# A change to a kernel

A Trainium2 kernel in Tile for eight cores. Each change is traced through the code before it is run; then its result is given, and at the end why.

## The inputs

From the reference program:

~~~python
kernel_name = 'mk_adj_resnorm_d1_adj_r2_fb7ef5'
~~~

The reference program's inputs, by name, type and shape, before any split over the cores:

~~~text
x: bfloat16 [128, 128, 384]
adj: bfloat16 [128, 128, 128]
L0_gnn_Wl: bfloat16 [2, 384, 384]
L0_gnn_bl: bfloat16 [2, 384]
L0_gnn_Ws: bfloat16 [2, 384, 384]
L0_gnn_bs: bfloat16 [2, 384]
L0_gnn_Wr: bfloat16 [2, 384, 384]
L0_gnn_br: bfloat16 [2, 384]
L0_gnn_ln_w: bfloat16 [2, 384]
L0_gnn_ln_b: bfloat16 [2, 384]
~~~

## The kernel

This version passes the check below.

~~~python
import math
import concourse.bass as bass
import concourse.tile as tile
from concourse import mybir
from concourse.kernels.custom_comms.operand import get_peer_info
from concourse.libnrt import PhysicalAddress, logical_to_physical_core_id
AF = mybir.ActivationFunctionType
ALU = mybir.AluOpType
AX = mybir.AxisListType
F32 = mybir.dt.float32
BF16 = mybir.dt.bfloat16
NB = 16
G = 2
NG = NB // G
P = 128
D = 384
C = 3
L = 2
def input_shard_spec():
    return {
        "x": (("core_a", "core_b", "hbm"), None, None),
        "adj": (("core_a", "core_b", "hbm"), None, None),
    }
ORDER = [(0, 0), (1, 0), (2, 0)]
for _g in range(NG):
    ORDER.append((_g, 1))
    if _g + 3 < NG:
        ORDER.append((_g + 3, 0))
NU = len(ORDER)
PIECES = [
    [(0, 0, 2), (1, 0, 2)], [(2, 0, 2), (3, 0, 2)], [(4, 0, 2)],
    [(5, 0, 1)], [(5, 1, 1)], [(6, 0, 1)], [(6, 1, 1)], [(7, 0, 1)], [(7, 1, 1)],
]
KAPPA = 2.0 ** -16
ALPHA = KAPPA / math.sqrt(D * 1e-12)
def kernel(tc, ins, outs):
    nc = tc.nc
    x, adj = ins["x"], ins["adj"]
    out = outs[0]
    inv_t = 1.0 / math.sqrt(float(D))
    inv_sqrt_d = 1.0 / math.sqrt(float(D))
    ET = mybir.EngineType
    with (
        tc.sbuf_pool(name="const", bufs=1) as const,
        tc.sbuf_pool(name="work", bufs=2) as work,
        tc.psum_pool(name="pt", bufs=2) as pt,
        tc.psum_pool(name="pu", bufs=2) as pu,
        tc.psum_pool(name="ph", bufs=2) as ph,
        tc.psum_pool(name="pc", bufs=2) as pc,
    ):
        xs = [const.tile([P, G, D], BF16, name=f"x{g}") for g in range(NG)]
        adjs = [const.tile([P, G, P], BF16, name=f"adj{g}") for g in range(NG)]
        biasr = const.tile([P, L, 3, D], BF16, name="biasr")
        bcols = const.tile([P, 3, L, C], BF16, name="bcols")
        gcol_b = const.tile([P, C], BF16, name="gcol_b")
        bcol_b = const.tile([P, C], BF16, name="bcol_b")
        g2 = const.tile([P, D], BF16, name="g2")
        b2 = const.tile([P, D], BF16, name="b2")
        xg = x[:, :, :].rearrange("(b g) i d -> g i b d", g=NG)
        ag = adj[:, :, :].rearrange("(b g) i j -> g i b j", g=NG)
        W = [ins["L0_gnn_W" + t] for t in "lsr"]
        Bv = [ins["L0_gnn_b" + t] for t in "lsr"]
        wraw = {}
        def load_w(l, t, eng):
            wraw[l, t] = const.tile([P, C, D], BF16, name=f"wraw{l}_{t}")[:]
            eng.dma_start(out=wraw[l, t], in_=W[t][l].rearrange("(c p) d -> p c d", p=P))
        def big():
            return work.tile([P, G, D], BF16, name="big", bufs=8)
        def load_bias(l):
            for t in range(3):
                nc.sync.dma_start(
                    out=biasr[:, l, t, :], in_=Bv[t][l, :].unsqueeze(0).broadcast_to([P, D])
                )
        def load_x(g):
            nc.sync.dma_start(out=xs[g][:], in_=xg[g])
            nc.sync.dma_start(out=adjs[g][:], in_=ag[g])
        load_x(0)
        for t in (0, 2, 1):
            load_w(0, t, nc.sync)
        for t in range(3):
            nc.sync.dma_start(out=bcols[:, t], in_=Bv[t][:, :].rearrange("l (c p) -> p l c", p=P))
        load_x(1)
        load_bias(0)
        load_x(2)
        for t in (0, 2, 1):
            load_w(1, t, nc.sync)
        load_x(3)
        load_bias(1)
        nc.sync.dma_start(out=gcol_b[:], in_=ins["L0_gnn_ln_w"][0, :].rearrange("(c p) -> p c", p=P))
        nc.sync.dma_start(out=bcol_b[:], in_=ins["L0_gnn_ln_b"][0, :].rearrange("(c p) -> p c", p=P))
        load_x(4)
        nc.sync.dma_start(out=g2[:], in_=ins["L0_gnn_ln_w"][1, :].unsqueeze(0).broadcast_to([P, D]))
        nc.sync.dma_start(out=b2[:], in_=ins["L0_gnn_ln_b"][1, :].unsqueeze(0).broadcast_to([P, D]))
        for g in range(5, NG):
            load_x(g)
        onesb = const.tile([P, P], BF16, name="onesb")
        nc.vector.memset(onesb[:], 1.0)
        ident = const.tile([P, P], BF16, name="ident")
        nc.gpsimd.affine_select(
            out=ident[:], in_=onesb[:], compare_op=ALU.is_equal, fill=0.0,
            base=0, pattern=[[-1, P]], channel_multiplier=1,
        )
        mhalf = const.tile([P, G], F32, name="mhalf")
        nc.vector.memset(mhalf[:], -0.5)
        onef = const.tile([P, 1], F32, name="onef")
        nc.vector.memset(onef[:], 1.0)
        notfirst = const.tile([P, 1], F32, name="notfirst")
        nc.gpsimd.affine_select(
            out=notfirst[:], in_=onef[:], compare_op=ALU.is_gt, fill=0.0,
            base=0, pattern=[[0, 1]], channel_multiplier=1,
        )
        zc = const.tile([P, 2], BF16, name="zc")
        zf = const.tile([P, 2], F32, name="zf")
        nc.vector.memset(zf[:], KAPPA * 1e-10)
        nc.vector.tensor_copy(out=zc[:, 0:1], in_=zf[:, 0:1])
        nc.vector.tensor_copy(out=zf[:, 1:2], in_=zc[:, 0:1])
        nc.vector.tensor_tensor(out=zc[:, 1:2], in0=zf[:, 0:1], in1=zf[:, 1:2], op=ALU.subtract)
        H = [const.tile([P, 2, D + 1], BF16, name=f"H{k}") for k in range(4)]
        for h in H:
            nc.vector.memset(h[:, :, D:D + 1], KAPPA)
        gcol = const.tile([P, C], F32, name="gcol")
        bcol = const.tile([P, C], F32, name="bcol")
        bsum = const.tile([P, L * 3], F32, name="bsum")
        recv = {
            (g, b0): const.tile([P, 7, nb, D], BF16, name=f"recv{g}_{b0}")
            for piece in PIECES for g, b0, nb in piece
        }
        def bias_sums():
            ps = pc.tile([P, D + 1], F32, name="cp")[:, :L * 3]
            for c in range(C):
                nc.tensor.matmul(
                    ps, lhsT=onesb[:], rhs=bcols[:, :, :, c].rearrange("p t l -> p (t l)"),
                    start=(c == 0), stop=(c == C - 1), skip_group_check=True,
                )
            nc.vector.tensor_scalar(
                out=bsum[:], in0=ps, scalar1=1.0 / D, scalar2=None, op0=ALU.mult
            )
        def prep_bias_dve(l):
            for t in range(3):
                k = t * L + l
                yield nc.vector.tensor_scalar(
                    out=biasr[:, l, t, :], in0=biasr[:, l, t, :],
                    scalar1=bsum[:, k:k + 1], scalar2=ALPHA, op0=ALU.subtract, op1=ALU.mult,
                )
            yield nc.vector.tensor_copy(out=biasr[0:1, l, 0, :], in_=biasr[0:1, l, 1, :])
        wT = [[const.tile([P, C, D], BF16, name=f"wT{l}_{t}") for t in range(3)] for l in range(L)]
        nmean = const.tile([P, L, 3, C], F32, name="nmean")
        wsums = {}
        def weight_sums(l, ts):
            if l not in wsums:
                ps = pc.tile([P, D + 1], F32, name="cp") if l == 0 else pu.tile([P, G * P], F32, name="u")
                wsums[l] = ps[:, :9].rearrange("p (t c) -> p t c", t=3)
            for t in ts:
                for c in range(C):
                    for ec in range(C):
                        nc.tensor.matmul(
                            wsums[l][:, t, c:c + 1], lhsT=wraw[l, t][:, ec, c * P:(c + 1) * P],
                            rhs=onesb[:, 0:1], start=(ec == 0), stop=(ec == C - 1),
                            skip_group_check=True,
                        )
        def weight_means(l, t0, t1):
            nc.vector.tensor_scalar(
                out=nmean[:, l, t0:t1], in0=wsums[l][:, t0:t1], scalar1=-ALPHA / D, scalar2=None,
                op0=ALU.mult,
            )
        def prep_w(l, t, c, eng):
            ps = pt.tile([P, 8 * P], BF16, name="tr")[:, :D]
            for ec in range(C):
                nc.tensor.transpose(
                    ps[:, ec * P:(ec + 1) * P], wraw[l, t][:, ec, c * P:(c + 1) * P], ident[:]
                )
            if eng is nc.scalar:
                eng.activation(
                    wT[l][t][:, c, :], ps, AF.Identity, scale=ALPHA, bias=nmean[:, l, t, c:c + 1]
                )
            else:
                eng.tensor_scalar(
                    out=wT[l][t][:, c, :], in0=ps, scalar1=ALPHA, scalar2=nmean[:, l, t, c:c + 1],
                    op0=ALU.mult, op1=ALU.add,
                )
        adj3 = [const.tile([P, G, 3, P], BF16, name=f"adj3_{g}") for g in range(NG)]
        nts = {}
        class Front:
            def __init__(self, u):
                self.g, self.l = ORDER[u]
            def transposes(self):
                g, l = self.g, self.l
                src = xs[g] if l == 0 else nts[g]
                self.tr = pt.tile([P, 8 * P], BF16, name="tr")[:].rearrange("p (k i) -> p k i", k=8)
                for c in range(C):
                    for b in range(G):
                        nc.tensor.transpose(
                            self.tr[:, c * G + b, :], src[:, b, c * P:(c + 1) * P], ident[:]
                        )
                if l == 0:
                    for b in range(G):
                        nc.tensor.transpose(self.tr[:, C * G + b, :], adjs[g][:, b, :], ident[:])
            def evacuate(self):
                g, l = self.g, self.l
                self.hT = work.tile([P, C, G, P], BF16, name="hT", bufs=3)
                if l == 0:
                    nc.scalar.copy(self.hT[:].rearrange("p c b i -> p (c b) i"), self.tr[:, :C * G])
                    at = work.tile([P, G, P], BF16, name="adjT")
                    nc.scalar.copy(at[:], self.tr[:, C * G:])
                    for t, (op, cm) in enumerate(
                        [(ALU.is_gt, 1), (ALU.is_equal, 1), (ALU.is_gt, -1)]
                    ):
                        nc.gpsimd.affine_select(
                            out=adj3[g][:, :, t, :], in_=at[:], compare_op=op, fill=0.0, base=0,
                            pattern=[[0, G], [-cm, P]], channel_multiplier=cm,
                        )
                else:
                    for c in range(C):
                        nc.scalar.activation(
                            self.hT[:, c], self.tr[:, c * G:(c + 1) * G], AF.Relu,
                            scale=gcol[:, c:c + 1], bias=bcol[:, c:c + 1],
                        )
            def scores(self):
                self.u = pu.tile([P, G * P], F32, name="u")[:].rearrange("p (b i) -> p b i", b=G)
                for b in range(G):
                    for c in range(C):
                        nc.tensor.matmul(
                            self.u[:, b, :], lhsT=self.hT[:, c, b, :], rhs=self.hT[:, c, b, :],
                            start=(b == 0 and c == 0), stop=(c == C - 1), skip_group_check=True,
                        )
            def rowmax(self):
                negm = work.tile([P, G], F32, name="negm")
                nc.vector.tensor_reduce(
                    out=negm[:], in_=self.u, axis=AX.X, op=ALU.max, negate=True
                )
                self.dm = work.tile([P, G, P], BF16, name="dm")
                nc.vector.tensor_tensor(
                    out=self.dm[:], in0=ident[:].unsqueeze(1).broadcast_to([P, G, P]),
                    in1=negm[:].unsqueeze(2).broadcast_to([P, G, P]), op=ALU.mult,
                )
            def submax(self):
                nc.tensor.matmul(
                    self.u, lhsT=onesb[:], rhs=self.dm[:], start=False, stop=True,
                    skip_group_check=True,
                )
            def exp(self):
                self.et = work.tile([P, G, P], BF16, name="et")
                nc.scalar.activation(self.et[:], self.u, AF.Exp, scale=inv_t)
            def mask(self):
                self.dl = work.tile([P, G, 3, P], BF16, name="dl")
                nc.vector.tensor_tensor(
                    out=self.dl[:], in0=self.et[:].unsqueeze(2).broadcast_to([P, G, 3, P]),
                    in1=adj3[self.g][:], op=ALU.mult,
                )
            def diag(self):
                self.dg = pu.tile([P, G * P], F32, name="u")[:].rearrange("p (b i) -> p b i", b=G)
                nc.tensor.matmul(
                    self.dg, lhsT=onesb[:], rhs=self.dl[:, :, 1, :], start=True, stop=True
                )
            def diag_sb(self):
                self.db = work.tile([P, G, P], BF16, name="db")
                nc.scalar.copy(self.db[:], self.dg)
            def own_state(self):
                self.hs = work.tile([P, C, G, P], BF16, name="hs")
                nc.vector.tensor_tensor(
                    out=self.hs[:], in0=self.hT[:],
                    in1=self.db[:].unsqueeze(1).broadcast_to([P, C, G, P]), op=ALU.mult,
                )
                nc.vector.tensor_copy(out=self.dl[0:1, :, 0, :], in_=self.db[0:1, :, :])
        fronts = {}
        hps, cps, sss, rr, t2s, ys, sums, sqs = {}, {}, {}, {}, {}, {}, {}, {}
        def unit(s):
            return s // G, s % G, ORDER[s // G][0], ORDER[s // G][1]
        def states(s):
            u, b, g, l = unit(s)
            f = fronts[u]
            for e, t in enumerate((0, 2)):
                hp = ph.tile([P, D], F32, name="hp")
                for c in range(C):
                    nc.tensor.matmul(
                        hp[:], lhsT=f.hT[:, c, b, :], rhs=wT[l][t][:, c, :],
                        start=(c == 0), stop=(c == C - 1),
                    )
                hps[s, e] = hp
        def states_sb(s):
            u, b, g, l = unit(s)
            h = H[s % len(H)]
            nc.vector.scalar_tensor_tensor(
                out=h[:, 0, :D], in0=hps.pop((s, 0))[:], scalar=notfirst[:], in1=biasr[:, l, 0, :],
                op0=ALU.mult, op1=ALU.add,
            )
            nc.vector.tensor_tensor(
                out=h[:, 1, :D], in0=hps.pop((s, 1))[:], in1=biasr[:, l, 2, :], op=ALU.add
            )
        def context(s):
            u, b, g, l = unit(s)
            f, h = fronts[u], H[s % len(H)]
            cp = cps[s] = pc.tile([P, D + 1], F32, name="cp")
            for c in range(C):
                nc.tensor.matmul(
                    cp[:, :D], lhsT=f.hs[:, c, b, :], rhs=wT[l][1][:, c, :],
                    start=(c == 0), stop=False, skip_group_check=True,
                )
            for e, t in enumerate((0, 2)):
                nc.tensor.matmul(
                    cp[:], lhsT=f.dl[:, b, t, :], rhs=h[:, e, :], start=False, stop=False,
                    skip_group_check=True,
                )
            for k in range(2):
                nc.tensor.matmul(
                    cp[:, D:D + 1], lhsT=f.et[:, b, :], rhs=zc[:, k:k + 1], start=False, stop=(k == 1),
                    skip_group_check=True,
                )
        def square(s):
            ss = work.tile([P, 1], F32, name="ss", bufs=4)
            junk = work.tile([P, D + 1], BF16, name="junk1")
            nc.scalar.activation(junk[:], cps[s][:], AF.Square, scale=inv_sqrt_d, accum_out=ss[:])
            r = rr[s] = work.tile([P, 1], F32, name="r", bufs=4)
            nc.gpsimd.tensor_tensor(out=r[:], in0=ss[:], in1=mhalf[:, 0:1], op=ALU.pow)
        def normed1(s):
            u, b, g, l = unit(s)
            if b == 0:
                nts[g] = big()
            nc.scalar.activation(
                nts[g][:, b, :], cps.pop(s)[:, :D], AF.Identity, scale=rr.pop(s)[:]
            )
        def normed2(s):
            t0 = work.tile([P, D], BF16, name="t0")
            nc.scalar.activation(t0[:], cps.pop(s)[:, :D], AF.Identity, scale=rr.pop(s)[:])
            t1 = work.tile([P, D], BF16, name="t1")
            nc.gpsimd.tensor_tensor(out=t1[:], in0=t0[:], in1=g2[:], op=ALU.mult)
            t2s[s] = t1
        def shifted(s):
            t1, t2 = t2s[s], work.tile([P, D], BF16, name="t2", bufs=3)
            nc.gpsimd.tensor_tensor(out=t2[:], in0=t1[:], in1=b2[:], op=ALU.add)
            t2s[s] = t2
        def normed2_act(s):
            t0 = t2s[s] = work.tile([P, D], BF16, name="t0")
            nc.scalar.activation(t0[:], cps.pop(s)[:, :D], AF.Identity, scale=rr.pop(s)[:])
        def affine_dve(s):
            t0, t2 = t2s[s], work.tile([P, D], BF16, name="t2", bufs=3)
            nc.vector.tensor_tensor(out=t2[:], in0=t0[:], in1=g2[:], op=ALU.mult)
            nc.vector.tensor_tensor(out=t2[:], in0=t2[:], in1=b2[:], op=ALU.add)
            t2s[s] = t2
        def normed2_dve(s):
            t1 = work.tile([P, D], BF16, name="t1")
            nc.vector.scalar_tensor_tensor(
                out=t1[:], in0=cps.pop(s)[:, :D], scalar=rr.pop(s)[:], in1=g2[:],
                op0=ALU.mult, op1=ALU.mult,
            )
            t2 = t2s[s] = work.tile([P, D], BF16, name="t2", bufs=3)
            nc.vector.tensor_tensor(out=t2[:], in0=t1[:], in1=b2[:], op=ALU.add)
        def residual(s):
            u, b, g, l = unit(s)
            if b == 0:
                ys[g] = big()
                sums[g] = work.tile([P, G], F32, name="sums")
                sqs[g] = work.tile([P, G], F32, name="sqs")
            nc.vector.scalar_tensor_tensor(
                out=ys[g][:, b, :], in0=t2s.pop(s)[:], scalar=0.0, in1=xs[g][:, b, :],
                op0=ALU.max, op1=ALU.add, accum_out=sums[g][:, b:b + 1],
            )
        def residual_sq(s):
            u, b, g, l = unit(s)
            junk = work.tile([P, D], BF16, name="junk")
            nc.scalar.activation(
                junk[:], ys[g][:, b, :], AF.Square, scale=inv_sqrt_d, accum_out=sqs[g][:, b:b + 1]
            )
        stat = {}
        def stats(g, b0, nb):
            sm, sq = sums[g][:, b0:b0 + nb], sqs[g][:, b0:b0 + nb]
            mu = work.tile([P, G], F32, name="mu")[:, :nb]
            v = work.tile([P, G], F32, name="v")[:, :nb]
            rs = work.tile([P, G], F32, name="rs")[:, :nb]
            nc.vector.tensor_scalar(out=mu, in0=sm, scalar1=1.0 / D, scalar2=None, op0=ALU.mult)
            nc.vector.scalar_tensor_tensor(
                out=v, in0=sm, scalar=-1.0 / (D * D), in1=sm, op0=ALU.mult, op1=ALU.mult
            )
            nc.vector.tensor_tensor(out=v, in0=v, in1=sq, op=ALU.add)
            nc.vector.tensor_scalar(
                out=v, in0=v, scalar1=0.0, scalar2=1e-5, op0=ALU.max, op1=ALU.add
            )
            nc.gpsimd.tensor_tensor(out=rs, in0=v, in1=mhalf[:, :nb], op=ALU.pow)
            stat[g, b0] = mu, rs
        o_rows = out[:, :, :].rearrange("(k g) p f -> g p k f", g=NG)
        o_cols = out[:, :, :].rearrange("(r b g) p f -> g b p r f", b=G, g=NG)
        def result(g, b0, nb):
            mu, rs = stat.pop((g, b0))
            for b in range(nb):
                nc.vector.tensor_scalar(
                    out=xs[g][:, b0 + b, :], in0=ys[g][:, b0 + b, :],
                    scalar1=mu[:, b:b + 1], scalar2=rs[:, b:b + 1],
                    op0=ALU.subtract, op1=ALU.mult,
                )
            nc.sync.dma_start(out=o_rows[g][:, b0:b0 + nb], in_=xs[g][:, b0:b0 + nb])
        def exchange(cc, k):
            local = cc.sems[0]
            for arm in tc.SwitchCoreId([ET.Pool, ET.SP], n=128):
                base = arm.logical - arm.logical % 8
                me = arm.logical % 8
                pa = [
                    PhysicalAddress.from_phys(
                        logical_to_physical_core_id(base + r, arm.node_id_4), node_id=arm.node_id_4
                    )
                    for r in range(8)
                ]
                peers = [get_peer_info(p, pa[0]) for p in pa]
                counts = [bin(q.peer_dma_mask).count("1") for q in peers]
                if me == 0:
                    cc.wait_inc(
                        cc.sems[k], sum(counts[1:]) * len(PIECES[k]),
                        acquire=[recv[g, b0][:] for g, b0, _ in PIECES[k]],
                    )
                    for g, b0, nb in PIECES[k]:
                        if nb == G:
                            nc.sync.dma_start(
                                out=o_rows[g][:, G:], in_=recv[g, b0][:].rearrange("p r b f -> p (r b) f")
                            )
                        else:
                            nc.sync.dma_start(out=o_cols[g][b0][:, 1:], in_=recv[g, b0][:, :, 0])
                    continue
                for g, b0, nb in PIECES[k]:
                    q = peers[me]
                    cc.remote_dma(
                        recv[g, b0][:, me - 1], xs[g][:, b0:b0 + nb], remote_sem=cc.sems[k],
                        pid=q.peer_pid, routing_id=q.peer_routing_id,
                        dma_engine_mask=q.peer_dma_mask, local_sem=local,
                    )
                if k == len(PIECES) - 1:
                    cc.wait_inc(
                        local, counts[me] * sum(len(p) for p in PIECES),
                        acquire_for_writing=[t[:] for t in xs], block_collective=True,
                    )
        NS = NU * G
        plan = {}
        def at(s, phase, fn):
            plan.setdefault((s, phase), []).append(fn)
        for u in range(NU):
            f = fronts[u] = Front(u)
            s0 = u * G
            late = 1 if u in (3, NU - 1) else 0
            if s0 - 5 >= 0:
                at(s0 - 5 + 2 * late, "pe_y", f.transposes)
            if s0 - 4 >= 0:
                at(s0 - 4 + 2 * late, "act_front", f.evacuate)
            if s0 - 3 >= 0:
                at(s0 - 3 + late, "pe_y" if late else "pe_x", f.scores)
                at(s0 - 3 + 2 * late, "dve_first" if late else "dve_front", f.rowmax)
            if s0 - 2 >= 0:
                at(s0 - 2 + late, "pe_x", f.submax)
                at(s0 - 2 + late, "act_front", f.exp)
                at(s0 - 2 + late, "dve_front", f.mask)
            if s0 - 1 >= 0:
                at(s0 - 1, "pe_y" if late else "pe_x", f.diag)
                at(s0 - 1 + late, "act_yq" if late else "act_front", f.diag_sb)
                at(s0 - 1 + late, "dve_own" if late else "dve_front", f.own_state)
        for s in range(NS):
            u, b, g, l = unit(s)
            at(s + 1, "act_sq", lambda s=s: square(s))
            if l == 0:
                at(s + 1, "act_n", lambda s=s: normed1(s))
            elif s < NS - 3:
                at(s + 1, "act_n", lambda s=s: normed2(s))
                at(s + 2, "pool_t", lambda s=s: shifted(s))
                at(s + 2, "dve_fin", lambda s=s: residual(s))
                at(s + 3, "act_yq", lambda s=s: residual_sq(s))
            else:
                if s < NS - 1:
                    at(s + 1, "act_n", lambda s=s: normed2_act(s))
                    at(s + 2, "dve_own", lambda s=s: affine_dve(s))
                else:
                    at(s + 2, "dve_own", lambda s=s: normed2_dve(s))
                at(s + 2, "dve_own", lambda s=s: residual(s))
                at(s + 3, "act_yq", lambda s=s: residual_sq(s))
        for k, piece in enumerate(PIECES):
            for g, b0, nb in piece:
                s = ORDER.index((g, 1)) * G + b0 + nb - 1
                a = b = 3
                at(s + a, "dve_stat", lambda a=(g, b0, nb): stats(*a))
                at(s + b, "dve_out", lambda a=(g, b0, nb): result(*a))
            at(s + b + 1, "exchange", k)
        at(0, "pe_y", lambda: weight_sums(1, (0, 1, 2)))
        at(1, "dve_first", lambda: weight_means(1, 0, 3))
        todo = [(t, c) for t in (0, 2, 1) for c in range(C)]
        for n, ((t, c), s) in enumerate(zip(todo, [1, 1, 2, 2, 3, 3, 4, 4, 5])):
            at(s, "w", lambda n=n, t=t, c=c: prep_w(1, t, c, nc.vector if n % 2 else nc.scalar))
        def late_consts():
            list(prep_bias_dve(1))
            nc.vector.tensor_copy(out=gcol[:], in_=gcol_b[:])
            nc.vector.tensor_copy(out=bcol[:], in_=bcol_b[:])
        at(2, "dve_late", late_consts)
        def start():
            f, f1 = fronts[0], fronts[1]
            warm = ph.tile([P, D], F32, name="hp")
            for _ in range(8):
                nc.tensor.matmul(
                    warm[:], lhsT=onesb[:], rhs=onesb[:].unsqueeze(1).broadcast_to([P, C, P]),
                    start=True, stop=True,
                )
            V, A = nc.vector, nc.scalar
            f.transposes()
            f.evacuate()
            weight_sums(0, (0,))
            weight_means(0, 0, 1)
            prep_w(0, 0, 0, V)
            prep_w(0, 0, 1, A)
            f.scores()
            prep_w(0, 0, 2, V)
            weight_sums(0, (2,))
            weight_means(0, 2, 3)
            f.rowmax()
            prep_w(0, 2, 0, A)
            f.submax()
            prep_w(0, 2, 1, V)
            f.exp()
            prep_w(0, 2, 2, A)
            f.mask()
            bias_sums()
            list(prep_bias_dve(0))
            states(0)
            weight_sums(0, (1,))
            weight_means(0, 1, 2)
            f.diag()
            f.diag_sb()
            prep_w(0, 1, 0, V)
            states_sb(0)
            prep_w(0, 1, 1, A)
            f.own_state()
            f1.transposes()
            f1.evacuate()
            prep_w(0, 1, 2, V)
            f1.scores()
            f1.rowmax()
            fronts[2].transposes()
        with tc.collective(
            replica_groups=[list(range(8))], shared_outs=[r[:] for r in recv.values()], sems=len(PIECES)
        ) as cc, tc.manual_schedule(engines={ET.PE, ET.Activation, ET.DVE, ET.Pool}):
            start()
            for s in range(NS + 8):
                def run(*phases):
                    for p in phases:
                        for fn in plan.pop((s, p), []):
                            fn()
                if s + 1 < NS:
                    states(s + 1)
                run("dve_first", "act_sq")
                for k in plan.pop((s, "exchange"), []):
                    exchange(cc, k)
                run("pool_t", "act_yq")
                run("dve_own")
                if s + 1 < NS:
                    states_sb(s + 1)
                run("dve_stat", "pe_x", "act_front", "act_n", "dve_front", "dve_fin")
                run("act_late", "dve_late", "dve_out")
                if s < NS:
                    context(s)
                run("w", "pe_y")
                if s == 7:
                    cc.wait_entry_barrier(synchronizes=[])
        assert not plan, plan.keys()
~~~

## The check

Each version is built for the chip and then run in the instruction-level simulator with its race detector on. The run must end, and the outputs must be finite and agree with the reference within bounds. A version can fail by a data race, a semaphore race, a deadlock, NaN or inf, wrong values, a read of memory that it has not written, or a refusal by the build. The simulator fills memory that was never written with NaN and refuses most reads of bytes that still belong to an earlier tile. Tile gives a tile its slot at its first write; tiles of one tag take their slots in the order in which the code first writes them, while other ready work may be reordered; a deadlock over slots is found when the kernel is built. The race detector takes semaphore waits and drains, with what follows from them, as order. Queue order serves between TensorE's matmuls and transposes, except in the row-tile case below; on another engine it does not order a compute instruction's write after an earlier compute instruction's read, whatever the distance. It also counts as data races, when nothing orders them, two engines on one PSUM bank and 32-partition quadrant, reads included; two matmuls from different row tiles of one tiling mode into one bank and quadrant; and two Pool instructions in which different Q7 cores both read or both write the same 16 partitions, the cores being counted from each operand's start partition. A wait on an engine's compute instruction covers its earlier compute instructions. Most reads of SBUF or PSUM bytes last written under another tensor's name are refused, padding included.

## Change 1, to the kernel above

~~~diff
--- before.py
+++ after.py
@@ -277,16 +277,18 @@
                         start=(c == 0), stop=(c == C - 1),
                     )
                 hps[s, e] = hp
-        def states_sb(s):
+        def states_sb(s, es=(0, 1)):
             u, b, g, l = unit(s)
             h = H[s % len(H)]
-            nc.vector.scalar_tensor_tensor(
-                out=h[:, 0, :D], in0=hps.pop((s, 0))[:], scalar=notfirst[:], in1=biasr[:, l, 0, :],
-                op0=ALU.mult, op1=ALU.add,
-            )
-            nc.vector.tensor_tensor(
-                out=h[:, 1, :D], in0=hps.pop((s, 1))[:], in1=biasr[:, l, 2, :], op=ALU.add
-            )
+            if 0 in es:
+                nc.vector.scalar_tensor_tensor(
+                    out=h[:, 0, :D], in0=hps.pop((s, 0))[:], scalar=notfirst[:],
+                    in1=biasr[:, l, 0, :], op0=ALU.mult, op1=ALU.add,
+                )
+            if 1 in es:
+                nc.vector.tensor_tensor(
+                    out=h[:, 1, :D], in0=hps.pop((s, 1))[:], in1=biasr[:, l, 2, :], op=ALU.add
+                )
         def context(s):
             u, b, g, l = unit(s)
             f, h = fronts[u], H[s % len(H)]
@@ -332,17 +334,15 @@
         def normed2_act(s):
             t0 = t2s[s] = work.tile([P, D], BF16, name="t0")
             nc.scalar.activation(t0[:], cps.pop(s)[:, :D], AF.Identity, scale=rr.pop(s)[:])
-        def affine_dve(s):
-            t0, t2 = t2s[s], work.tile([P, D], BF16, name="t2", bufs=3)
-            nc.vector.tensor_tensor(out=t2[:], in0=t0[:], in1=g2[:], op=ALU.mult)
-            nc.vector.tensor_tensor(out=t2[:], in0=t2[:], in1=b2[:], op=ALU.add)
-            t2s[s] = t2
         def normed2_dve(s):
             t1 = work.tile([P, D], BF16, name="t1")
-            nc.vector.scalar_tensor_tensor(
-                out=t1[:], in0=cps.pop(s)[:, :D], scalar=rr.pop(s)[:], in1=g2[:],
-                op0=ALU.mult, op1=ALU.mult,
-            )
+            if s in t2s:
+                nc.vector.tensor_tensor(out=t1[:], in0=t2s[s][:], in1=g2[:], op=ALU.mult)
+            else:
+                nc.vector.scalar_tensor_tensor(
+                    out=t1[:], in0=cps.pop(s)[:, :D], scalar=rr.pop(s)[:], in1=g2[:],
+                    op0=ALU.mult, op1=ALU.mult,
+                )
             t2 = t2s[s] = work.tile([P, D], BF16, name="t2", bufs=3)
             nc.vector.tensor_tensor(out=t2[:], in0=t1[:], in1=b2[:], op=ALU.add)
         def residual(s):
@@ -362,21 +362,27 @@
                 junk[:], ys[g][:, b, :], AF.Square, scale=inv_sqrt_d, accum_out=sqs[g][:, b:b + 1]
             )
         stat = {}
-        def stats(g, b0, nb):
-            sm, sq = sums[g][:, b0:b0 + nb], sqs[g][:, b0:b0 + nb]
-            mu = work.tile([P, G], F32, name="mu")[:, :nb]
-            v = work.tile([P, G], F32, name="v")[:, :nb]
-            rs = work.tile([P, G], F32, name="rs")[:, :nb]
+        def mean(g, b0, nb):
+            sm = sums[g][:, b0:b0 + nb]
+            mu = work.tile([P, G], F32, name="mu", bufs=4)[:, :nb]
+            v = work.tile([P, G], F32, name="v", bufs=4)[:, :nb]
             nc.vector.tensor_scalar(out=mu, in0=sm, scalar1=1.0 / D, scalar2=None, op0=ALU.mult)
             nc.vector.scalar_tensor_tensor(
                 out=v, in0=sm, scalar=-1.0 / (D * D), in1=sm, op0=ALU.mult, op1=ALU.mult
             )
-            nc.vector.tensor_tensor(out=v, in0=v, in1=sq, op=ALU.add)
+            stat[g, b0] = mu, v
+        def spread(g, b0, nb):
+            mu, v = stat[g, b0]
+            rs = work.tile([P, G], F32, name="rs", bufs=4)[:, :nb]
+            nc.vector.tensor_tensor(out=v, in0=v, in1=sqs[g][:, b0:b0 + nb], op=ALU.add)
             nc.vector.tensor_scalar(
                 out=v, in0=v, scalar1=0.0, scalar2=1e-5, op0=ALU.max, op1=ALU.add
             )
             nc.gpsimd.tensor_tensor(out=rs, in0=v, in1=mhalf[:, :nb], op=ALU.pow)
             stat[g, b0] = mu, rs
+        def stats(g, b0, nb):
+            mean(g, b0, nb)
+            spread(g, b0, nb)
         o_rows = out[:, :, :].rearrange("(k g) p f -> g p k f", g=NG)
         o_cols = out[:, :, :].rearrange("(r b g) p f -> g b p r f", b=G, g=NG)
         def result(g, b0, nb):
@@ -428,8 +434,10 @@
                     )
         NS = NU * G
         plan = {}
+        TAIL = NS - 3
         def at(s, phase, fn):
-            plan.setdefault((s, phase), []).append(fn)
+            if s < TAIL:
+                plan.setdefault((s, phase), []).append(fn)
         for u in range(NU):
             f = fronts[u] = Front(u)
             s0 = u * G
@@ -454,26 +462,18 @@
             at(s + 1, "act_sq", lambda s=s: square(s))
             if l == 0:
                 at(s + 1, "act_n", lambda s=s: normed1(s))
-            elif s < NS - 3:
+            else:
                 at(s + 1, "act_n", lambda s=s: normed2(s))
                 at(s + 2, "pool_t", lambda s=s: shifted(s))
                 at(s + 2, "dve_fin", lambda s=s: residual(s))
                 at(s + 3, "act_yq", lambda s=s: residual_sq(s))
-            else:
-                if s < NS - 1:
-                    at(s + 1, "act_n", lambda s=s: normed2_act(s))
-                    at(s + 2, "dve_own", lambda s=s: affine_dve(s))
-                else:
-                    at(s + 2, "dve_own", lambda s=s: normed2_dve(s))
-                at(s + 2, "dve_own", lambda s=s: residual(s))
-                at(s + 3, "act_yq", lambda s=s: residual_sq(s))
         for k, piece in enumerate(PIECES):
             for g, b0, nb in piece:
                 s = ORDER.index((g, 1)) * G + b0 + nb - 1
-                a = b = 3
-                at(s + a, "dve_stat", lambda a=(g, b0, nb): stats(*a))
-                at(s + b, "dve_out", lambda a=(g, b0, nb): result(*a))
-            at(s + b + 1, "exchange", k)
+                at(s + 3, "dve_stat", lambda a=(g, b0, nb): stats(*a))
+                at(s + 3, "dve_out", lambda a=(g, b0, nb): result(*a))
+            at(s + 4, "exchange", k)
+        at(TAIL - 1, "dve_fin", lambda: mean(5, 0, 1))
         at(0, "pe_y", lambda: weight_sums(1, (0, 1, 2)))
         at(1, "dve_first", lambda: weight_means(1, 0, 3))
         todo = [(t, c) for t in (0, 2, 1) for c in range(C)]
@@ -484,6 +484,70 @@
             nc.vector.tensor_copy(out=gcol[:], in_=gcol_b[:])
             nc.vector.tensor_copy(out=bcol[:], in_=bcol_b[:])
         at(2, "dve_late", late_consts)
+        def tail(cc):
+            f = fronts[NU - 1]
+            s = NS - 3
+            states(s + 1)
+            f.rowmax()
+            square(s - 1)
+            shifted(s - 2)
+            residual_sq(s - 3)
+            spread(5, 0, 1)
+            f.submax()
+            f.exp()
+            states_sb(s + 1)
+            normed2(s - 1)
+            f.mask()
+            context(s)
+            f.diag()
+            result(5, 0, 1)
+            residual(s - 2)
+            mean(5, 1, 1)
+            states(s + 2)
+            square(s)
+            exchange(cc, 3)
+            shifted(s - 1)
+            f.diag_sb()
+            residual_sq(s - 2)
+            f.own_state()
+            normed2_act(s)
+            states_sb(s + 2, (0,))
+            spread(5, 1, 1)
+            states_sb(s + 2, (1,))
+            context(s + 1)
+            context(s + 2)
+            residual(s - 1)
+            mean(6, 0, 1)
+            square(s + 1)
+            result(5, 1, 1)
+            exchange(cc, 4)
+            residual_sq(s - 1)
+            normed2_act(s + 1)
+            normed2_dve(s)
+            square(s + 2)
+            residual(s)
+            mean(6, 1, 1)
+            spread(6, 0, 1)
+            residual_sq(s)
+            normed2_dve(s + 1)
+            result(6, 0, 1)
+            exchange(cc, 5)
+            residual(s + 1)
+            mean(7, 0, 1)
+            spread(6, 1, 1)
+            residual_sq(s + 1)
+            normed2_dve(s + 2)
+            result(6, 1, 1)
+            exchange(cc, 6)
+            residual(s + 2)
+            mean(7, 1, 1)
+            spread(7, 0, 1)
+            residual_sq(s + 2)
+            result(7, 0, 1)
+            spread(7, 1, 1)
+            exchange(cc, 7)
+            result(7, 1, 1)
+            exchange(cc, 8)
         def start():
             f, f1 = fronts[0], fronts[1]
             warm = ph.tile([P, D], F32, name="hp")
@@ -531,25 +595,23 @@
             replica_groups=[list(range(8))], shared_outs=[r[:] for r in recv.values()], sems=len(PIECES)
         ) as cc, tc.manual_schedule(engines={ET.PE, ET.Activation, ET.DVE, ET.Pool}):
             start()
-            for s in range(NS + 8):
+            for s in range(TAIL):
                 def run(*phases):
                     for p in phases:
                         for fn in plan.pop((s, p), []):
                             fn()
-                if s + 1 < NS:
-                    states(s + 1)
+                states(s + 1)
                 run("dve_first", "act_sq")
                 for k in plan.pop((s, "exchange"), []):
                     exchange(cc, k)
                 run("pool_t", "act_yq")
                 run("dve_own")
-                if s + 1 < NS:
-                    states_sb(s + 1)
+                states_sb(s + 1)
                 run("dve_stat", "pe_x", "act_front", "act_n", "dve_front", "dve_fin")
                 run("act_late", "dve_late", "dve_out")
-                if s < NS:
-                    context(s)
+                context(s)
                 run("w", "pe_y")
                 if s == 7:
                     cc.wait_entry_barrier(synchronizes=[])
+            tail(cc)
         assert not plan, plan.keys()
~~~

### Trace

1. The hunks, in order.
   - `states_sb` gains `es`, so its two DVE instructions can be issued apart. It touches the `hp` banks and `H[s % 4]`.
   - `affine_dve` goes; `normed2_dve` takes the SBUF path when `s in t2s`. Tags `t0`, `t1`, `t2`.
   - `stats` splits into `mean` and `spread`; `mu`, `v`, `rs` go to `bufs=4`; `stat` holds `(mu, v)` and later `(mu, rs)`.
   - `TAIL = NS - 3`; `at` drops entries at or past it.
   - The three-way branch for the last steps goes; `mean(5, 0, 1)` is added at `TAIL - 1`.
   - `tail(cc)` writes out the remaining instructions by hand.
   - The loop runs to `TAIL`, then `tail(cc)`.

2. Numbers. `ORDER` has 16 entries, so NS = 32 and TAIL = 29. (5,1) is u=13 (steps 26, 27), (6,1) is u=14 (28, 29), (7,1) is u=15 (30, 31). In `tail`, s = 29.

3. Is every dropped entry replaced?
   - Front 15 has s0 = 30, late = 1. Transposes fall at 27, evacuate at 28, scores at 28, all in the loop. `rowmax`, `submax`, `exp`, `mask`, `diag` (29) and `diag_sb`, `own_state` (30) are dropped, and each appears once in `tail`. Front 14 ends at 27.
   - `states` and `states_sb`: the loop's last trip, s=28, does 29; `tail` does 30 and 31, the latter's two halves as `(0,)` and `(1,)`. `context`: loop to 28, tail 29, 30, 31.
   - `square`: loop to 27, tail 28 to 31. `normed2(27)` and `shifted(26)` are at 28. The tail has `shifted(27)`, `normed2(28)`, `shifted(28)`, `normed2_act(29)`, `normed2_act(30)` and `normed2_dve` for 29, 30, 31.
   - `residual`: 26 is at 28; the tail has 27 to 31. `residual_sq`: 25 is at 28; the tail has 26 to 31.
   - Piece 2 (g=4, s=23) has stats at 26 and exchange at 27, in the loop. Pieces 3 to 8 are exchanged in the tail as 3, 4, 5, 6, 7, 8.
   Nothing is missing or doubled. Entries below 29 use only phases that the loop still runs, so `assert not plan` holds.

4. Is `mean(5, 0, 1)` ahead of the write of `sums[5]`? `residual(26)` is put in (28, "dve_fin") by the earlier `for s` loop, and `mean` is appended afterwards. The list runs in order, so the sum is written first.

5. `stat` and the square sums. For (5,0): mean at 28, `residual_sq(26)`, `spread`, `result`. For (5,1): `residual(27)`, mean, `residual_sq(27)`, spread, result. For (6,0): `residual(28)`, mean, `residual_sq(28)`, spread, result. For (6,1): `residual(29)`, mean, `residual_sq(29)`, spread, result. For (7,0): `residual(30)`, mean, `residual_sq(30)`, spread, result. For (7,1): `residual(31)`, mean, `residual_sq(31)`, spread, result. No `pop` meets a `(mu, v)` pair, and no column of `sqs` is read unwritten.

6. The arithmetic of `spread` is that of the old `stats`. `normed2_dve(29)` and `(30)` find `t2s[s]` set by `normed2_act`, giving t0*g2 in bf16 and then + b2, as `affine_dve` did. For 31, `t2s` has no key, so the PSUM path pops `cps[31]` and `rr[31]`, which `square(31)` and `context(31)` made. `residual` pops `t2s`, so no stale key redirects a step. The operands are SBUF bf16 at partition 0, and the other path has only one tensor input from PSUM; both are legal for VectorE.

7. Slots: can a first write wait for a release that stands later on a blocked queue?
   - `hp` (2): `states(30)` needs both readers of `states_sb(29)`, in the loop. `states(31)` needs `states_sb(30)`, earlier in `tail`; DVE reaches that after `rowmax` and `spread(5,0,1)`, which wait for nothing behind `states(31)` on PE.
   - `cp` (2): context 29 needs `normed2(27)`; 30 needs `normed2(28)`; 31 needs `normed2_act(29)`. All are written above. `normed2_act(29)` needs `square(29)`, also above.
   - `u` (2): u15 is held until `exp`; `dg15` takes the bank that `diag_sb` of front 14 freed at 27.
   - `t0` (2): 29 and 30 are alive together, and 30 takes the slot of 28, whose Pool reader was issued in `normed2(28)`. No third follows.
   - `t1` (2): 29 follows `shifted(27)`, 30 follows `shifted(28)`, 31 follows the add of 29. `t2` (3): 29, 30, 31 follow residuals 26, 27, 28.
   These close without a cycle.

8. The new four-deep tags run (4), (5,0), (5,1), (6,0), (6,1), (7,0), (7,1). `mu` of (6,1) reuses (4), whose result is at 26; (7,0) reuses (5,0) after `result(5,0,1)`; (7,1) reuses (5,1) after `result(5,1,1)`. `v` ends at the Pool `pow` in `spread`, earlier still; `rs` repeats the order of `mu`. With two buffers, `mean(6,0,1)` would have reused the slot of (5,0) and `mean(6,1,1)` that of (5,1), each after its result. Four is ample.

9. `sums` and `sqs` (2): `sums[7]`, first written in `residual(30)`, reuses `sums[5]`, last read by `mean(5,1,1)`. `sqs[7]`, first written in `residual_sq(30)`, reuses `sqs[5]`, last read by `spread(5,1,1)`. Both reads are earlier. `big` (8): ys6 and ys7 are allocations 15 and 16, reusing slots around nts4 and ys2, read out long before.

10. `H`: step 30 writes H[2], last read by `context(26)`; step 31 writes H[3], last read by `context(27)`. `context(31)` comes after both halves of `states_sb(31)`. The `KAPPA` column is untouched.

11. Front 15: `mask` writes `dl`, whose slot was front 13's, read to `context(27)`. `diag` reads row kind 1; `own_state` writes kind 0 on partition 0, before `context(30)`. `hs`, `et`, `db` alternate likewise.

12. Does `result` overwrite something still needed? `result(5,0,1)` stands before `residual(27)`, but it writes `xs[5][:, 0]` and the residual reads `xs[5][:, 1]`. `residual(26)`, the reader of column 0, ran at 28. `exchange(cc, 7)` sends `xs[7][:, 0]` while `result(7,1,1)` writes column 1: disjoint bytes. Each exchange follows its own result.

13. Collective waits. `exchange` is untouched. Core 0's `wait_inc` at piece 3 may hold its queue before `shifted(28)`, but peers send without waiting for core 0, so their increments come. The local wait stays at k = 8, called last, with all nine pieces issued. The entry barrier at s == 7 is inside the loop.

14. PSUM sharing between engines: `square(31)` on ACT and `normed2_dve(31)` on DVE read one bank. The Trainium skill says even two reads collide by bank and quadrant. Tile orders same-bank pairs within a tensor, and the second also needs `rr[31]`, which descends from the first. The split `states_sb` reads two separate banks.

15. Every instruction is present once, each after its producers, and the slots free in order. The riskiest new access is the DVE chain through `stat` split around `residual_sq`, with `v` living across steps; `bufs=4` and the order `residual_sq(s + 2)` before `spread(7, 1, 1)` close it. The forecast is a pass.

Verdict before the run: it passes the check (chance of passing: 92 in 100).

### Result

The version passed the check.

## Why change 1 passed

A near version failed with a data race:

~~~text
concourse.bass_interp.WorkerRaceCondition: Worker process crashed during simulation: 1 (exit code 1), 2 (exit code 1), 3 (exit code 1), 4 (exit code 1), 5 (exit code 1), 6 (exit code 1), 7 (exit code 1), 8 (exit code 1)
Worker 1 raised bass_rust.RaceCondition: Multi-core race on recv4_0_206: prior op issued by core 5, current op issued by core 5 (detected on core 0)
WRITE(recv4_0_206) without proper synchronization with prior op WRITE(recv4_0_206) that updates collective_2_88 to 8, but this WRITE only waited on collective_2_88 >= 0.
[cut]
~~~

From that version to this one:

~~~diff
--- before.py
+++ after.py
@@ -491,5 +491,4 @@
             f.rowmax()
             square(s - 1)
-            exchange(cc, 2)
             shifted(s - 2)
             residual_sq(s - 3)
~~~

The easiest place to break is the seam between planned steps and the handwritten `tail(cc)`. NS is 32 and TAIL is 29, and `at` drops only entries with `s >= TAIL`. Piece 2 is `(4, 0, 2)`. (4,1) is entry 11 of `ORDER`, so its s is 23, and `at(s + 4, "exchange", k)` files the exchange at 27. The loop over `range(TAIL)` still runs it. The tail must therefore start at `exchange(cc, 3)`, and it does: pieces 3 to 8, each once, after their results.

The near version differs only by an `exchange(cc, 2)` after `square(s - 1)`. Each sending core then writes its slice of the (4,0) receive buffer twice, with nothing making the second write wait for the first. The message names this: both WRITEs to `recv4_0_206` are by core 5, the prior one updates `collective_2_88` to 8, and the later waited only for `>= 0`. The message gives no source lines, but only `exchange(cc, 2)` writes that buffer, once per call and sending core, so the pair is the loop's send and the tail's.

The deciding rule comes from the message: a remote write over bytes of an earlier remote write by another instruction needs proper synchronization with that write, which here means being ordered after `collective_2_88` reached 8. Nothing in the sending arm does: its only `wait_inc` is the one on the local semaphore, at the last piece. The pass is a simulator result; the chip was not run.

The trace in hindsight. The forecast was right. Step 3 decided it: it put piece 2's exchange at 27 in the loop and counted 3 to 8 once in the tail.

Two steps hold false words. Step 3: "25 is at 28" is wrong; step 25 belongs to (7,0), layer 0, and has no `residual_sq`; the last one in the loop is 23, at 26. Step 13: "may hold its queue before `shifted(28)`" is wrong, since `wait_inc` by default executes nothing; later accesses of the acquired buffers wait, here the stores on `nc.sync`. That "nothing is missing or doubled" stands despite the first slip. The other slot and step counts recompute. The run leaves no race, slot or value doubt open in the simulator.

To carry over. To carry over: when the end of a planned schedule is unrolled by hand, compute the step of every planned send and confirm each piece is sent exactly once across the loop and the tail, because a second remote write to the same receive slice by another instruction is a race unless something makes it wait for the first.
